# A change to a kernel

A Trainium2 kernel in Tile. Each change is traced through the code before it is run; then its result is given, and at the end why.

## The kernel

This version passes the check below.

~~~python
import math
from contextlib import ExitStack
import concourse.bass as bass
import concourse.tile as tile
from concourse import mybir
from concourse.masks import make_identity
from concourse._compat import with_exitstack
F32 = mybir.dt.float32
F32R = mybir.dt.float32r
F16 = mybir.dt.float16
BF16 = mybir.dt.bfloat16
AF = mybir.ActivationFunctionType
ALU = mybir.AluOpType
AX = mybir.AxisListType
PSUM = bass.MemoryType.PSUM
DRAM = bass.MemoryType.DRAM
P = 128
D = 512
S = 2048
DK = 256
NH = 8
DH = 32
BLK = 512
NBLK = S // BLK
NP = BLK // P
SB = 256
NSB = BLK // SB
PSB = SB // P
NS = 3
HI = 1000
XPRE_POOL = lambda b: b < 7
AHEAD = 3
RAMP = 12
LXP = 1
SK_POOL = lambda b: b < 7
CT_ACT = False
POOLMIX = lambda i, j: j == 1 and i > 0
BUF_GP = 1
BUF_OP = 1
BUF_XHP = 4
BUF_XNP = 1
BUF_XTP = 2
BUF_CTP = 2
BUF_QDP = 3
BUF_EVP = 3
BUF_MP = 2
PRI = dict(load=0, smax=0, expo=0, attv=0, outp=0, proj=0, stack=0, vproj=0, stats=0, mix=0, chain=-1000, raw=0)
LASTN = 1
LASTM = 3
YS = True
EARLY = 10
LAGS = (30,) * 8
NV = 2
MIXN = 2
MIXP = (3.25,)*4
MIXL = 1
HALF = 1
ORDER = "MeoaMgPlsMMvSMpOM"
BUF_W = 2
BUF_X1 = 2
BUF_PJ = 1
BUF_PH = 1
BUF_EP = 2
BUF_XPRE = 1
PSTEPS = (0,1,1,2)
SP0 = 1
CAP = 1.0
NORM0 = True
D_MH = 0
D_QD = 7
D_X1 = 0
D_OUT = 0
D_ST = 0
BUF_XP = 10
PE_MIX = ((), (), (), (), (0, 1, 2, 3), (0, 1, 2, 3), (0, 1, 2, 3), (1, 2, 3))
SPLITS = (1, 1, 1, 1, 1, 1, 1, 1)
CHAINS = ((0,), (1,), (2,), (3,), (4,), (5,), (6,), (7,))
BUF_SK = 2
PE_IN = ((), (), (), (), (), (), (), ())
HDP = 'xtp'
NM = 24
EPS_LN = 1e-5
EPS_RMS = 1.1920929e-07
ITERS = 50
SYNC = 10
TAU = 0.1
QK_CAP = 2048.0
M_UNIT = 16384.0
NEG = 32768.0
NEG_K = 16384.0
W_CAP = 4096.0
S_UNIT = 8.0
@with_exitstack
def gated_xattn_mhc_kernel(
    ctx: ExitStack,
    tc: tile.TileContext,
    x: bass.AP,
    xT: bass.AP,
    cx: bass.AP,
    mask: bass.AP,
    g_x: bass.AP,
    g_f: bass.AP,
    wqkT: bass.AP,
    bqk: bass.AP,
    wvT: bass.AP,
    bv: bass.AP,
    woT: bass.AP,
    bo: bass.AP,
    wmT: bass.AP,
    base: bass.AP,
    gate: bass.AP,
    wb: bass.AP,
    out: bass.AP,
):
    nc = tc.nc
    V, A, G, T, SY = nc.vector, nc.scalar, nc.gpsimd, nc.tensor, nc.sync
    B = x.shape[0]
    NTOT = B * NBLK
    const = ctx.enter_context(tc.tile_pool(name="const", bufs=1))
    dram = ctx.enter_context(tc.tile_pool(name="dram", bufs=1, space=DRAM))
    def ctile(shape, dt, name):
        return const.tile(shape, dt, tag=name, name=name)
    ident = ctile([P, P], F32, "ident")
    make_identity(nc, ident)
    sel = ctile([P, 32], F32, "sel")
    for g in range(4):
        V.tensor_copy(sel[32 * g : 32 * g + 32, :], ident[32 * g : 32 * g + 32, 32 * g : 32 * g + 32])
    eps_ln = ctile([P, 1], F32, "eps_ln")
    V.memset(eps_ln, EPS_LN)
    eps_rms = ctile([P, 1], F32, "eps_rms")
    V.memset(eps_rms, EPS_RMS)
    ident16 = ctile([P, P], F16, "ident16")
    V.tensor_copy(ident16, ident)
    onesb = ctile([P, P], F32, "onesb")
    V.memset(onesb, 1.0)
    WqkH = ctile([P, 4, 512], F16, "WqkH")
    WqkL = ctile([P, 4, 512], F16, "WqkL")
    Wv = ctile([P, 4, DK], F32, "Wv")
    WoH = ctile([P, 2, 512], F32R, "WoH")
    WoL = ctile([P, 2, 512], F32R, "WoL")
    WbH = ctile([P, 4, 512], F16, "WbH")
    WbL = ctile([P, 4, 512], F16, "WbL")
    Wm = ctile([P, 16, 32], F32, "Wm")
    wsum = ctile([P, NM], F32, "wsum")
    bqs = ctile([P, 4], F32, "bqs")
    bvc = ctile([P, 2], F32, "bvc")
    bor = ctile([3, 512], F32R, "bor")
    bo6 = ctile([P, 512], BF16, "bo6")
    MR = [ctile([P, BLK], BF16, f"MR{i}") for i in range(2)]
    cs3 = ctile([3, 2], F32, "cs3")
    base_t = ctile([P, NM], F32, "base_t")
    maskT = ctile([P, B * 16], F32, "maskT")
    esc = ctile([P, B * 16], F32, "esc")
    ebi = ctile([P, B * 16], F32, "ebi")
    kap = ctile([P, 1], F32, "kap")
    tgf = ctile([P, 1], F32, "tgf")
    sg = ctile([P, 2], F32, "sg")
    ibw = ctile([P, 1], F32, "ibw")
    eye4 = ctile([P, 16], F32, "eye4")
    blk = ctile([P, 32], F32, "blk")
    mrow_d = dram.tile([6, B * S], BF16, tag="mrow_d", name="mrow_d")
    mneg_d = dram.tile([1, B * S], F16, tag="mneg_d", name="mneg_d")
    brow_d = dram.tile([3, 512], F32, tag="brow_d", name="brow_d")
    QK = [ctile([99, 2, NH, SB], F16, f"QK{i}") for i in range(NS)]
    QS = [t[:, 0] for t in QK]
    KS = [t[:, 1] for t in QK]
    xp_ = ctx.enter_context(tc.tile_pool(name="xp", bufs=BUF_XP))
    ln0 = ctx.enter_context(tc.tile_pool(name="ln0", bufs=3))
    xsp = ctx.enter_context(tc.tile_pool(name="xsp", bufs=2))
    xnp = ctx.enter_context(tc.tile_pool(name="xnp", bufs=BUF_XNP))
    xhp = ctx.enter_context(tc.tile_pool(name="xhp", bufs=BUF_XHP))
    evp = ctx.enter_context(tc.tile_pool(name="evp", bufs=BUF_EVP))
    ctp = ctx.enter_context(tc.tile_pool(name="ctp", bufs=BUF_CTP))
    xtp = ctx.enter_context(tc.tile_pool(name="xtp", bufs=BUF_XTP))
    ep = ctx.enter_context(tc.tile_pool(name="ep", bufs=BUF_EP))
    mp = ctx.enter_context(tc.tile_pool(name="mp", bufs=BUF_MP))
    qdp = ctx.enter_context(tc.tile_pool(name="qdp", bufs=BUF_QDP, space=DRAM))
    ps_s = ctx.enter_context(tc.tile_pool(name="ps_s", bufs=2, space=PSUM))
    ps_p = ctx.enter_context(tc.tile_pool(name="ps_p", bufs=2, space=PSUM))
    ps_t = ctx.enter_context(tc.tile_pool(name="ps_t", bufs=2, space=PSUM))
    VF = [ctile([P, 2, DK], F32, f"VF{i}") for i in range(NV)]
    xtile = {}
    late = []
    live = [True]
    def defer(k, tag, fn):
        if k == 0:
            fn()
        else:
            late.append([k, fn, tag])
    def tick():
        for e in late:
            e[0] -= 1
        flush(lambda e: e[0] <= 0)
    def flush(which):
        for e in [e for e in late if which(e)]:
            late.remove(e)
            e[1]()
    rawx = {}
    nmean = {}
    rstd1 = {}
    nb1 = {}
    sq2 = {}
    x1s = {}
    G4 = {}
    ob = {}
    def load_x(n):
        b, k = divmod(n, NBLK)
        xtile[n] = []
        for c in (0, 2):
            t = xp_.tile([P, 2, BLK], F32, tag="xt", name="xt")
            SY.dma_start(t, x[b, c * P : (c + 2) * P, k * BLK : (k + 1) * BLK].rearrange("(c p) s -> p c s", p=P))
            xtile[n] += [t[:, 0], t[:, 1]]
    EXP_SET = "natural_log_exp_and_others"
    def rsqrt(pool, v, eps, n, name, nm=4):
        r = pool.tile([P, nm], F32, tag=f"{name}_r", name=f"{name}_r")[:, :n]
        A.activation(r, v, AF.Ln, bias=eps)
        A.activation(r, r, AF.Exp, scale=-0.5)
        t = pool.tile([P, nm], F32, tag=f"{name}_t", name=f"{name}_t")[:, :n]
        V.tensor_tensor(t, r, r, ALU.mult)
        u = pool.tile([P, nm], F32, tag=f"{name}_u", name=f"{name}_u")[:, :n]
        V.scalar_tensor_tensor(u, v, eps, t, ALU.add, ALU.mult)
        V.tensor_scalar(u, u, -0.5, 1.5, ALU.mult, ALU.add)
        V.tensor_tensor(r, r, u, ALU.mult)
        return r
    def finish_stats(b, nm, var):
        r = rsqrt(ln0, var, eps_ln, 4, "ln1")
        nb = ln0.tile([P, 4], F32, tag="nb1", name="nb1")
        V.tensor_tensor(nb, nm, r, ALU.mult)
        nmean[b], rstd1[b], nb1[b] = nm, r, nb
    last = {}
    qds = {}
    def proj(n):
        b, k = divmod(n, NBLK)
        xt = xtile[n]
        hs, ls = [], []
        for c in range(4):
            xn = xnp.tile([P, BLK], F32, tag="xn", name="xn")
            if n == 0 and c > 1:
                A.activation(xn, xt[c], AF.Identity, scale=rstd1[b][:, c : c + 1], bias=nb1[b][:, c : c + 1])
            else:
                G.tensor_scalar(xn, xt[c], rstd1[b][:, c : c + 1], nb1[b][:, c : c + 1], ALU.mult, ALU.add)
            h = xhp.tile([P, BLK], F16, tag="xh", name="xh")
            A.activation(h, xt[c], AF.Identity, scale=rstd1[b][:, c : c + 1], bias=nb1[b][:, c : c + 1])
            l = xhp.tile([P, BLK], F16, tag="xl", name="xl")
            (V if n == 0 and c > 1 else G).tensor_tensor(l, xn, h, ALU.subtract)
            hs.append(h)
            ls.append(l)
        if NORM0:
            yield
        qd = qdp.tile([2, 2, NSB, 2, P, SB], F16, tag="qd", name="qd")
        qds[n] = qd
        for m in range(4):
            ps = ps_p.tile([P, BLK], F32, tag="p", name="qk")
            ms = slice(m * P, (m + 1) * P)
            for c in range(4):
                T.matmul(ps, WqkH[:, c, ms], hs[c], start=(c == 0), stop=False)
                T.matmul(ps, WqkH[:, c, ms], ls[c], start=False, stop=False)
                mm = T.matmul(ps, WqkL[:, c, ms], hs[c], start=False, stop=(c == 3))
            ev = evp.tile([P, NSB, 2, SB], F16, tag="ev", name="ev")
            p2 = ps.rearrange("p (j s) -> p j s", j=NSB)
            hi, lo = (0, 1) if m < 2 else (1, 0)
            ae = A.activation(ev[:, :, hi, :], p2, AF.Identity, bias=bqs[:, m : m + 1])
            ve = V.scalar_tensor_tensor(ev[:, :, lo, :], p2, bqs[:, m : m + 1], ev[:, :, hi, :], ALU.add, ALU.subtract)
            defer(D_QD, "qd", lambda m=m, ev=ev: SY.dma_start(qd[m // 2, m % 2].rearrange("j t p s -> p (j t) s"), ev.rearrange("p j t s -> p (j t) s")))
            if n == LASTN and m == LASTM:
                last.update(pe=mm, act=ae, dve=ve)
            yield
    def stack(m):
        n, j = divmod(m, NSB)
        i = m % NS
        flush(lambda e: e[2] == "qd")
        qd = qds[n]
        SY.dma_start(
            QK[i][0 : 2 * DH].rearrange("q k (m h) s -> q (k m) (h s)", m=2),
            qd[:, :, j].rearrange("k m t (r h) s -> (t r) (k m) (h s)", r=DH),
        )
        for k in range(2):
            sd = SY.dma_start(
                QK[i][2 * DH : 3 * DH, k].rearrange("q (m h) s -> q m (h s)", m=2),
                qd[k, :, j, k].rearrange("m (r h) s -> r m (h s)", r=DH),
            )
        off = n * BLK + j * SB
        SY.dma_start(KS[i][96:97, :, :], mneg_d[:, off : off + SB].unsqueeze(1).broadcast_to([1, NH, SB]))
        last["st"] = sd
    cts = {}
    def ctload(i):
        b, p = divmod(i, 8)
        cts[i] = ctp.tile([P, 4, 2 * P], F32, tag="ct", name="ct")
        SY.dma_start(cts[i], cx[b, :, 2 * p * P : 2 * (p + 1) * P].rearrange("(c p) s -> p c s", p=P))
    def vproj(i):
        if i not in cts:
            ctload(i)
        ct = cts.pop(i)
        ps = ps_p.tile([P, 2, DK], F32, tag="p", name="vp")
        for h in range(2):
            for c in range(4):
                T.matmul(ps[:, h, :], ct[:, c, h * P : (h + 1) * P], Wv[:, c, :], start=(c == 0), stop=(c == 3))
        A.activation(VF[i % NV], ps, AF.Copy, scale=1.0 / S_UNIT)
    def smax(t):
        m, p = divmod(t, PSB)
        q, kk = QS[m % NS], KS[m % NS]
        sl = slice(p * P, (p + 1) * P)
        sc = ps_s.tile([P, NH, P], F32, tag="s", name="smax")
        for h in range(NH):
            T.matmul(sc[:, h, :], q[0:97, h, sl], kk[0:97, h, sl], start=True, stop=True)
        mx = sc[:, 0, 0:NH]
        V.tensor_reduce(mx, sc, AX.X, ALU.max)
        mq = mp.tile([P, 2, NH], F16, tag="mq", name="mq")
        V.tensor_scalar(mq[:, 0, :], mx, 1.0 / M_UNIT, None, ALU.mult)
        V.scalar_tensor_tensor(mq[:, 1, :], mx, 1.0 / M_UNIT, mq[:, 0, :], ALU.mult, ALU.subtract)
        mt = sc[0 : 2 * NH, 1, :].bitcast(F16)[:, 0:P]
        T.transpose(mt, mq.rearrange("p r h -> p (r h)"), ident16)
        mh = mp.tile([2 * NH, P], F16, tag="mh", name="mh")
        A.copy(mh, mt)
        def put():
            last["mh"] = SY.dma_start(q[97:99, :, sl], mh)
        defer(D_MH, t, put)
    with tc.tile_pool(name="set", bufs=1) as st:
        def stile(shape, dt, name, tag=None):
            return st.tile(shape, dt, tag=tag or name, name=name)
        def ptile(w, name):
            return ps_p.tile([P, BLK], F32, tag="p", name=name)[:, :w]
        def split3(parts, a, shape, name):
            left = stile(shape, F32, name)
            V.tensor_copy(parts[:, 0, :], a)
            V.tensor_tensor(left, a, parts[:, 0, :], ALU.subtract)
            V.tensor_copy(parts[:, 1, :], left)
            V.tensor_tensor(parts[:, 2, :], left, parts[:, 1, :], ALU.subtract)
        wq = stile([P, 4, 512], F32, "wq", "w4")
        SY.dma_start(wq, wqkT.rearrange("(c p) e -> p c e", p=P))
        gx = stile([P, 1], F32, "gx")
        A.dma_start(gx, g_x.partition_broadcast(P))
        gf = stile([P, 1], F32, "gf")
        A.dma_start(gf, g_f.partition_broadcast(P))
        gt = stile([P, 1], F32, "gt")
        A.dma_start(gt, gate.partition_broadcast(P))
        bb = stile([P, 512], F32, "bb")
        A.dma_start(bb, bqk.partition_broadcast(P))
        bcol = stile([P, 4], F32, "bcol")
        for m in range(4):
            A.dma_start(bcol[:, m : m + 1], bqk[m * P : (m + 1) * P].rearrange("(h r) -> r h", r=DH))
        mkt = stile([B * 16, P], F32, "mkt")
        A.dma_start(mkt, mask.rearrange("b (k w) -> (b k) w", w=P))
        for n in range(NBLK):
            load_x(n)
        SY.dma_start(Wv, wvT.rearrange("(c p) e -> p c e", p=P))
        ctload(0)
        SY.dma_start(bvc, bv.rearrange("(g p) -> p g", p=P))
        for val, rows in ((NEG, [t[96:97] for t in QS]), (-M_UNIT, [r for t in KS for r in (t[97:98], t[98:99])])):
            crow = stile([1, NH, SB], F16, f"crow{int(val)}")
            V.memset(crow, val)
            for r in rows:
                SY.dma_start(r, crow)
        tgx = stile([P, 1], F32, "tgx")
        A.activation(tgx, gx, AF.Tanh)
        A.activation(tgf, gf, AF.Tanh)
        A.activation(sg[:, 0:1], gt, AF.Sigmoid)
        A.activation(sg[:, 1:2], gt, AF.Sigmoid, scale=-1.0)
        tc.keep_in_program_order(A.preload_act_table_set(EXP_SET))
        V.memset(eye4, 0.0)
        for i in range(4):
            V.tensor_copy(eye4[:, 5 * i : 5 * i + 1], onesb[:, 0:1])
        V.tensor_reduce(blk, ident.rearrange("p (t j) -> p t j", j=4), AX.X, ALU.add)
        wab = stile([P, 4, 512], F32, "wab")
        V.scalar_tensor_tensor(wab, wq, -1.0, wq, ALU.mult, ALU.max)
        l1 = ptile(512, "l1")
        for c in range(4):
            T.matmul(l1, onesb, wab[:, c, :], start=(c == 0), stop=(c == 3))
        bab = stile([P, 512], F32, "bab")
        V.scalar_tensor_tensor(bab, bb, -1.0, bb, ALU.mult, ALU.max)
        V.scalar_tensor_tensor(bab, l1, math.sqrt(S), bab, ALU.mult, ALU.add)
        bmx = stile([P, 2], F32, "bmx")
        V.tensor_reduce(bmx, bab.rearrange("p (t e) -> p t e", t=2), AX.X, ALU.max)
        V.tensor_scalar(bmx, bmx, 1e-18, 1.0 / QK_CAP, ALU.max, ALU.mult)
        al = stile([P, 2], F32, "al")
        V.reciprocal(al, bmx)
        V.tensor_tensor(kap, bmx[:, 0:1], bmx[:, 1:2], ALU.mult)
        V.tensor_scalar(kap, kap, 1.0 / math.sqrt(DH), None, ALU.mult)
        for t in range(2):
            sl = slice(256 * t, 256 * t + 256)
            V.tensor_scalar(wq[:, :, sl], wq[:, :, sl], al[:, t : t + 1], None, ALU.mult)
        vw, vh, vl = (
            wq.rearrange("p c (m h r) -> p (c m) h r", h=4, r=DH),
            WqkH.rearrange("p c (m r h) -> p (c m) h r", h=4, r=DH),
            WqkL.rearrange("p c (m r h) -> p (c m) h r", h=4, r=DH),
        )
        A.copy(vh, vw)
        V.tensor_tensor(vl, vw, vh, ALU.subtract)
        for t in range(2):
            V.tensor_scalar(bqs[:, 2 * t : 2 * t + 2], bcol[:, 2 * t : 2 * t + 2], al[:, t : t + 1], None, ALU.mult)
        bns = stile([P, 4, NBLK, 6], F32, "bns")
        mv = stile([P, 4, 2], F32, "mv")
        for k in range(NBLK):
            for c in range(4):
                V.bn_stats(bns[:, c, k, :], xtile[k][c])
        for c in range(4):
            V.bn_aggr(mv[:, c, :], bns[:, c].rearrange("p k s -> p (k s)"))
        nm = ln0.tile([P, 4], F32, tag="nmean", name="nmean")
        V.tensor_scalar(nm, mv[:, :, 0], -1.0, None, ALU.mult)
        var0 = stile([P, 4], F32, "var0")
        V.tensor_copy(var0, mv[:, :, 1])
        finish_stats(0, nm, var0)
        on = stile([B * 16, P], F32, "on")
        V.tensor_scalar(on, mkt, 0.0, None, ALU.is_gt)
        ng = stile([B * 16, P], F16, "ng")
        V.tensor_scalar(ng, on, 1.0, NEG_K, ALU.subtract, ALU.mult)
        SY.dma_start(mneg_d.rearrange("o (k w) -> (o k) w", w=P), ng)
        vproj(0)
        for _ in proj(0):
            pass
        stack(0)
        sd_ = [last["st"]]
        mh = stile([B * 16, 3, P], BF16, "mh")
        split3(mh, mkt, [B * 16, P], "mks")
        for r, t in enumerate((0, 0, 1, 0, 1, 2)):
            SY.dma_start(mrow_d[r : r + 1, :].rearrange("o (k w) -> (o k) w", w=P), mh[:, t, :])
        mT = ptile(B * 16, "mT")
        T.transpose(mT, mkt, ident[: B * 16, : B * 16])
        V.tensor_copy(maskT, mT)
        onT = stile([P, B * 16], F32, "onT")
        V.tensor_scalar(onT, maskT, 0.0, None, ALU.is_gt)
        anp = ptile(B * 16, "anp")
        T.matmul(anp, onesb, onT, start=True, stop=True)
        any_ = stile([P, B * 16], F32, "any_")
        V.tensor_scalar(any_, anp, 0.0, None, ALU.is_gt)
        V.tensor_scalar(esc, onT, kap, None, ALU.mult)
        V.tensor_tensor(ebi, onT, any_, ALU.subtract)
        V.tensor_scalar(ebi, ebi, 1e9, None, ALU.mult)
        for t in range(2):
            smax(t)
        with tc.issue_after(sd_[0].ins):
            load_x(NBLK)
        ctload(1)
        pj = proj(1)
        for _ in range(4 if NORM0 else 3):
            next(pj)
        stack(1)
        with ExitStack() as behind:
            for i in last.values():
                behind.enter_context(tc.issue_after(i.ins))
            wo = stile([P, 2, 512], F32, "wo", "w2")
            SY.dma_start(wo, woT.rearrange("(c p) d -> p c d", p=P))
            V.tensor_scalar(wo, wo, tgx, None, ALU.mult)
            A.copy(WoH, wo)
            V.tensor_tensor(WoL, wo, WoH.bitcast(F32), ALU.subtract)
            bo32 = stile([1, 512], F32, "bo32")
            SY.dma_start(bo32, bo.rearrange("(o e) -> o e", o=1))
            V.tensor_scalar(bo32, bo32, tgx[0:1, :], None, ALU.mult)
            boh = stile([1, 2, 512], F32R, "boh")
            V.tensor_copy(boh[:, 0, :], bo32)
            V.tensor_tensor(boh[:, 1, :], bo32, boh[:, 0, :].bitcast(F32), ALU.subtract)
            for t, r in ((0, 0), (1, 1), (0, 2)):
                SY.dma_start(brow_d[r : r + 1, :], boh[:, t, :].bitcast(F32))
            SY.dma_start(bor.bitcast(F32), brow_d)
            bo3 = stile([1, 3, 512], BF16, "bo3")
            split3(bo3, bo32, [1, 512], "bos")
            for t in [bo6] + MR:
                V.memset(t, 0.0)
            for r, t in enumerate((0, 1, 0, 2, 1, 0)):
                SY.dma_start(bo6[r : r + 1, :], bo3[:, t, :])
            V.memset(Wm, 0.0)
            V.memset(Wm[:, :, NM : NM + 1], 1.0)
            SY.dma_start(Wm[:, :, 0:NM], wmT.rearrange("(c p) m -> p c m", p=P))
            ws = ps_t.tile([P, BLK], F32, tag="t", name="ws")
            for k in range(16):
                T.matmul(ws[:, 0:32], onesb, Wm[:, k, :], start=(k == 0), stop=(k == 15))
            A.copy(wsum, ws[:, :NM])
            SY.dma_start(base_t, base.partition_broadcast(P))
            V.memset(cs3[:, 0:1], 1.0)
            V.tensor_copy(cs3[:, 1:2], ident[0:3, 2:3])
            V.tensor_tensor(cs3[:, 0:1], cs3[:, 0:1], cs3[:, 1:2], ALU.subtract)
            wbr = stile([P, 4, 512], F32, "wbr", "w4")
            SY.dma_start(wbr, wb.rearrange("(c p) e -> p c e", p=P))
            wmx = stile([P, 1], F32, "wmx")
            V.tensor_reduce(wmx, wbr.rearrange("p c e -> p (c e)"), AX.X, ALU.max, apply_absolute_value=True)
            wms = ps_t.tile([P, BLK], F32, tag="t", name="wms")[:, 0:1]
            T.matmul(wms, onesb, wmx, start=True, stop=True)
            V.tensor_scalar(ibw, wms, 1e-18, 1.0 / W_CAP, ALU.max, ALU.mult)
            sbw = stile([P, 1], F32, "sbw")
            V.reciprocal(sbw, ibw)
            V.tensor_scalar(wbr, wbr, sbw, None, ALU.mult)
            A.copy(WbH, wbr)
            V.tensor_tensor(WbL, wbr, WbH, ALU.subtract)
    lnp = ctx.enter_context(tc.tile_pool(name="lnp", bufs=3))
    op_ = ctx.enter_context(tc.tile_pool(name="op", bufs=BUF_OP))
    gp = ctx.enter_context(tc.tile_pool(name="gp", bufs=BUF_GP))
    fp = ctx.enter_context(tc.tile_pool(name="fp", bufs=2))
    f1 = ctx.enter_context(tc.tile_pool(name="f1", bufs=1))
    skp = ctx.enter_context(tc.tile_pool(name="skp", bufs=2))
    x1d = ctx.enter_context(tc.tile_pool(name="x1d", bufs=8, space=DRAM))
    mdp = ctx.enter_context(tc.tile_pool(name="mdp", bufs=4, space=DRAM))
    def stats(b):
        lgs = xsp.tile([P, 512], F32, tag="lgs", name="lgs", bufs=1)
        for q4 in range(5):
            if q4 > 0:
                flush(lambda e: e[2] == "st")
                lg = ps_t.tile([P, 512], F32, tag="t", name="lgx")
                for g in range(4):
                    T.matmul(lg[32 * g : 32 * g + 32, :], Wm[:, 4 * q4 - 4 + g, :], xts[g // 2][:, g % 2], start=True, stop=True)
                if q4 == 1:
                    V.tensor_copy(lgs, lg)
                else:
                    V.tensor_tensor(lgs, lg, lgs, ALU.add)
            if q4 < 4:
                xts = []
                def ld(q4=q4, xts=xts):
                    for g in range(2):
                        xt_ = xtp.tile([P, 2, 512], F32, tag="xTt", name="xTt")
                        k = 4 * q4 + 2 * g
                        SY.dma_start(xt_, xT[b, k * P : (k + 2) * P, :].rearrange("(g p) d -> p g d", p=P))
                        xts.append(xt_)
                defer(D_ST, "st", ld)
                yield 1
        rp = ps_t.tile([P, 4, 32], F32, tag="t", name="rawp")
        for c in range(4):
            T.matmul(rp[:, c, :], lgs[:, c * P : (c + 1) * P], sel, start=True, stop=True)
        rw = lnp.tile([P, 4, 32], F32, tag="rawx", name="rawx")
        V.tensor_copy(rw, rp)
        rawx[b] = rw
        if b == 0:
            return
        nm = ln0.tile([P, 4], F32, tag="nmean", name="nmean")
        V.tensor_scalar(nm, rw[:, :, NM], -1.0 / S, None, ALU.mult)
        yield 1
        sq = lnp.tile([P, 4, 2], F32, tag="sq1", name="sq1")
        xs = None
        for i in range(9):
            now = xs
            if i < 8:
                xs = xtp.tile([P, 2, BLK], F32, tag="xTt", name="xs")
                c, k = divmod(i, 2)
                SY.dma_start(xs.rearrange("p k s -> p (k s)"), x[b, c * P : (c + 1) * P, 2 * k * BLK : 2 * (k + 1) * BLK])
            if i > 0:
                c, k = divmod(i - 1, 2)
                A.activation(now, now, AF.Square, bias=nm[:, c : c + 1], accum_out=sq[:, c, k : k + 1])
            if b > 1 or i % 3 == 2:
                yield 1
        var = lnp.tile([P, 4], F32, tag="var1", name="var1")
        V.tensor_reduce(var, sq, AX.X, ALU.add)
        V.tensor_scalar(var, var, 1.0 / S, None, ALU.mult)
        finish_stats(b, nm, var)
        yield 1
    es = {}
    def expo(t):
        flush(lambda e: e[2] == t)
        m, p = divmod(t, PSB)
        q, kk = QS[m % NS], KS[m % NS]
        sl = slice(p * P, (p + 1) * P)
        sc = ps_s.tile([P, NH, P], F32, tag="s", name="sT")
        for h in range(NH):
            T.matmul(sc[:, h, :], kk[0:99, h, sl], q[0:99, h, sl], start=True, stop=True)
        e32 = ep.tile([P, NH, P], F32, tag="e32", name="e32")
        A.activation(e32, sc, AF.Exp, bias=ebi[:, t : t + 1], scale=esc[:, t : t + 1])
        es[t] = e32
    def attv(t):
        n, p = divmod(t, NP)
        if p == 0:
            ob[n] = op_.tile([P, 2, BLK], F32, tag="o", name="o")
        o = ob[n]
        e32 = es.pop(t)
        e4 = e32.rearrange("p (g h) s -> p h g s", g=2)
        us = ps_t.tile([P, 2, 2, P], F32, tag="t", name="u")
        vf = VF[t // 2 % NV][:, t % 2]
        for h in range(4):
            T.matmul(us[32 * h : 32 * h + 32, 1], onesb[:, 0:32], e4[:, h], start=True, stop=True)
        for g in range(2):
            for h in range(4):
                c = 32 * (4 * g + h)
                T.matmul(us[32 * h : 32 * h + 32, 0, g, :], vf[:, c : c + 32], e4[:, h, g], start=True, stop=True)
        r = mp.tile([P, 2, P], F32, tag="rc", name="rc")
        A.activation(r, us[:, 1], AF.Ln, scale=1.0 / S_UNIT)
        A.activation(r, r, AF.Exp, scale=-1.0)
        V.tensor_tensor(o[:, :, p * P : (p + 1) * P], us[:, 0], r, ALU.mult)
    def outp(n):
        b, k = divmod(n, NBLK)
        o = ob.pop(n)
        for g in range(2):
            gi = A.activation(o[:, g], o[:, g], AF.Gelu, bias=bvc[:, g : g + 1])
        with tc.issue_after(gi.ins), tc.high_priority():
            A.preload_act_table_set(EXP_SET)
        mb = gp.tile([P, BLK], F32, tag="mb", name="mb")
        SY.dma_start(mb, mask[b, k * BLK : (k + 1) * BLK].partition_broadcast(P))
        G.tensor_tensor(o, o, mb.unsqueeze(1).broadcast_to([P, 2, BLK]), ALU.mult)
        j0 = n * NP
        gt_ = op_.tile([P, NP, DK + 1], F32, tag="gT", name="gT")
        G.tensor_copy(gt_[:, :, DK], maskT[:, j0 : j0 + NP])
        yield
        for q in range(2):
            pt = ps_t.tile([P, 2, 2, P], F32, tag="t", name="gTp")
            for j in range(2):
                for e in range(2):
                    T.transpose(pt[:, j, e, :], o[:, e, (2 * q + j) * P : (2 * q + j + 1) * P], ident)
            V.tensor_copy(gt_[:, 2 * q : 2 * q + 2, 0:DK], pt.rearrange("p j e s -> p j (e s)"))
        g4 = ps_t.tile([P, DK + 1], F32, tag="t", name="g4")
        for p in range(NP):
            T.matmul(g4[32 * p : 32 * p + 32, :], Wm[:, k * NP + p, :], gt_[:, p, :], start=True, stop=True)
        if k == 0:
            g4s = lnp.tile([P, DK + 1], F32, tag="g4s", name="g4s", bufs=2)
            V.tensor_copy(g4s, g4)
            G4[b] = g4s
        else:
            V.tensor_tensor(G4[b], g4, G4[b], ALU.add)
        mr = MR[n % 2]
        SY.dma_start(mr[0:6, :], mrow_d[:, n * BLK : (n + 1) * BLK])
        gh = gp.tile([P, 2, BLK], F32R, tag="gh", name="gh")
        A.copy(gh, o)
        gl = gp.tile([P, 2, BLK], F32R, tag="gl", name="gl")
        G.tensor_tensor(gl, o, gh.bitcast(F32), ALU.subtract)
        if k == 0:
            sq2[b] = lnp.tile([P, 4, NBLK], F32, tag="sq2", name="sq2")
            x1s[b] = x1d.tile([D, S], F32, tag="x1s", name="x1s")
        xt = xtile.pop(n)
        yield
        for c in range(4):
            ps = ps_p.tile([P, BLK], F32, tag="p", name="op")
            cs = slice(c * P, (c + 1) * P)
            for e in range(2):
                T.matmul(ps, WoH[:, e, cs], gh[:, e], start=(e == 0), stop=False)
                T.matmul(ps, WoH[:, e, cs], gl[:, e], start=False, stop=False)
                T.matmul(ps, WoL[:, e, cs], gh[:, e], start=False, stop=False)
            T.matmul(ps, bo6[:, cs], mr, start=False, stop=True)
            V.tensor_tensor(xt[c], ps, xt[c], ALU.add)
            jk = fp.tile([P, BLK], BF16, tag="ph", name="junk2", bufs=BUF_PH)
            A.activation(jk, xt[c], AF.Square, bias=nmean[b][:, c : c + 1], accum_out=sq2[b][:, c, k : k + 1])
            defer(D_X1, "x1", lambda cs=cs, c=c: SY.dma_start(x1s[b][cs, k * BLK : (k + 1) * BLK], xt[c]))
            yield
    raws = {}
    def rawmap(b):
        gtp = ps_t.tile([P, 3, 32], F32, tag="t", name="gtp")
        for e in range(2):
            T.matmul(gtp[:, e, :], G4[b][:, e * P : (e + 1) * P], sel, start=True, stop=True)
        T.matmul(gtp[0:3, 2, :], G4[b][:, DK : DK + 1].broadcast_to([P, 3]), sel, start=True, stop=True)
        gth = f1.tile([P, 2, 32], F32R, tag="gth", name="gth")
        V.tensor_copy(gth, gtp[:, 0:2, :])
        gtl = f1.tile([P, 2, 32], F32R, tag="gtl", name="gtl")
        V.tensor_tensor(gtl, gtp[:, 0:2, :], gth.bitcast(F32), ALU.subtract)
        ch3 = f1.tile([3, 32], F32R, tag="ch3", name="ch3")
        V.tensor_copy(ch3, gtp[0:3, 2, :])
        cl3 = f1.tile([3, 32], F32, tag="cl3", name="cl3")
        V.tensor_tensor(cl3, gtp[0:3, 2, :], ch3.bitcast(F32), ALU.subtract)
        V.tensor_scalar(cl3, cl3, cs3[:, 1:2], None, ALU.mult)
        c3 = f1.tile([3, 32], F32R, tag="c3", name="c3")
        V.scalar_tensor_tensor(c3, ch3.bitcast(F32), cs3[:, 0:1], cl3, ALU.mult, ALU.add)
        la = ps_t.tile([32, 512], F32, tag="t", name="la")
        for e in range(2):
            T.matmul(la, gth[:, e, :], WoH[:, e, :], start=(e == 0), stop=False)
            T.matmul(la, gth[:, e, :], WoL[:, e, :], start=False, stop=False)
            T.matmul(la, gtl[:, e, :], WoH[:, e, :], start=False, stop=False)
        T.matmul(la, c3, bor, start=False, stop=True)
        las = ep.tile([P, 512], F32, tag="eh", name="las", bufs=1)[0:32, :]
        A.copy(las, la)
        lt = ps_t.tile([P, 4, 32], F32, tag="t", name="lt")
        for c in range(4):
            T.transpose(lt[:, c, :], las[:, c * P : (c + 1) * P], ident[:32, :32])
        rw = lnp.tile([P, 4, 34], F32, tag="raw", name="raw")
        V.tensor_tensor(rw[:, :, 0:32], lt, rawx[b], ALU.add)
        V.tensor_reduce(rw[:, :, 32], sq2[b], AX.X, ALU.add)
        V.tensor_copy(rw[:, :, 33], nmean[b])
        raws[b] = rw
    NTM = 4 * max(len(c) for c in CHAINS)
    def ffn(bs):
        NT = 4 * len(bs)
        b = bs[-1]
        pe_mix = [PE_MIX[q - B] or PE_IN[q - B] for q in bs]
        tg = ""
        split = SPLITS[b - B]
        raw = f1.tile([P, NTM, 34], F32, tag="raw" + tg, name="raw", bufs=1)[:, :NT]
        for j, q in enumerate(bs):
            V.tensor_copy(raw[:, 4 * j : 4 * j + 4], raws.pop(q))
        sqv, m1 = raw[:, :, 32], raw[:, :, 33]
        def tl(n, name, shape=None):
            keep = name in ("Et", "sm", "pre", "prc", "post")
            bufs = 3 if keep else BUF_SK if name in ("L", "E", "W", "rt", "nmn", "mean") else 1
            return skp.tile([P, NTM] if shape else [P, NTM, n], F32, tag=name + tg, name=name, bufs=bufs)[:, :NT]
        mean = tl(1, "mean", [P, NT])
        V.tensor_scalar(mean, raw[:, :, NM], 1.0 / S, None, ALU.mult)
        dm = tl(1, "dm", [P, NT])
        V.tensor_tensor(dm, mean, m1, ALU.add)
        V.tensor_tensor(dm, dm, dm, ALU.mult)
        var = tl(1, "var", [P, NT])
        V.scalar_tensor_tensor(var, sqv, 1.0 / S, dm, ALU.mult, ALU.subtract)
        V.tensor_scalar(var, var, 0.0, None, ALU.max)
        rstd = rsqrt(skp, var, eps_ln, NT, "ln2" + tg, NTM)
        ms = tl(1, "ms", [P, NT])
        V.tensor_tensor(ms, rstd, rstd, ALU.mult)
        V.tensor_tensor(ms, ms, var, ALU.mult)
        rrms = rsqrt(skp, ms, eps_rms, NT, "rms" + tg, NTM)
        sc_ = tl(1, "sc_", [P, NT])
        V.tensor_tensor(sc_, rrms, rstd, ALU.mult)
        def bc(t, n):
            return t.unsqueeze(2).broadcast_to([P, NT, n])
        lg = tl(NM, "lg")
        V.tensor_tensor(lg, bc(mean, NM), wsum.unsqueeze(1).broadcast_to([P, NT, NM]), ALU.mult)
        V.tensor_tensor(lg, raw[:, :, 0:NM], lg, ALU.subtract)
        V.tensor_tensor(lg, lg, bc(sc_, NM), ALU.mult)
        V.tensor_tensor(lg, lg, base_t.unsqueeze(1).broadcast_to([P, NT, NM]), ALU.add)
        pp = lg[:, :, 16:24].rearrange("p n (w j) -> p n w j", j=4)
        mx = tl(2, "mx2")
        mxb = mx.unsqueeze(3).broadcast_to([P, NT, 2, 4])
        V.tensor_reduce(mx, pp, AX.X, ALU.max)
        hp = tl(8, "hp")
        hp4 = hp.rearrange("p n (w j) -> p n w j", j=4)
        b4 = lambda t: t.unsqueeze(2).broadcast_to([P, t.shape[1], 4])
        V.tensor_tensor(hp4, pp, mxb, ALU.subtract)
        A.activation(hp, hp, AF.Exp)
        V.tensor_reduce(mx, hp4, AX.X, ALU.add)
        V.reciprocal(mx, mx)
        V.tensor_tensor(hp4, hp4, mxb, ALU.mult)
        rt = tl(1, "rt", [P, NT])
        V.tensor_scalar(rt, rstd, tgf, None, ALU.mult)
        nmn = tl(1, "nmn", [P, NT])
        V.tensor_scalar(nmn, mean, -1.0, None, ALU.mult)
        pre = tl(4, "pre")
        V.tensor_tensor(pre, hp[:, :, 0:4], bc(rstd, 4), ALU.mult)
        prc = tl(1, "prc", [P, NT])
        V.tensor_reduce(prc, pre, AX.X, ALU.add)
        V.tensor_tensor(prc, prc, nmn, ALU.mult)
        post = tl(4, "post")
        V.tensor_scalar(post, hp[:, :, 4:8], tgf, ibw, ALU.mult, ALU.mult)
        recs = [None] * len(bs)
        for j, q in enumerate(bs):
            if not pe_mix[j]:
                continue
            h = slice(4 * j, 4 * j + 4)
            rc = skp.tile([P, 4, 4, 4], F32, tag="rcd", name="rcd", bufs=1)
            b4_ = lambda t: t[:, h].unsqueeze(2).broadcast_to([P, 4, 4])
            V.tensor_copy(rc[:, :, :, 0], pre[:, h])
            V.tensor_copy(rc[:, :, :, 1], b4_(nmn))
            V.tensor_copy(rc[:, :, :, 2], b4_(mean))
            V.tensor_copy(rc[:, :, :, 3], b4_(mean))
            rd = mdp.tile([512, 16], F32, tag="rd", name="rd")
            SY.dma_start(rd.rearrange("(n p) (j r) -> p n j r", p=P, r=4), rc)
            recs[j] = skp.tile([P, 16, 4], F32, tag="rec", name="rec", bufs=4)
            SY.dma_start(recs[j], rd.rearrange("(q t) (j r) -> (t j) q r", t=32, r=4))
        L = tl(16, "L")
        V.tensor_scalar(L, lg[:, :, 0:16], 1.0 / TAU, None, ALU.mult)
        E = tl(16, "E")
        sm = tl(4, "sm")
        rows = L.rearrange("p n (i j) -> p (n i) j", j=4)
        erow = E.rearrange("p n (i j) -> p (n i) j", j=4)
        smf = sm.rearrange("p n i -> p (n i)")
        L4 = L.rearrange("p n (i j) -> p n i j", j=4)
        E4 = E.rearrange("p n (i j) -> p n i j", j=4)
        colb = sm.unsqueeze(2).broadcast_to([P, NT, 4, 4])
        for ax in range(2):
            V.tensor_reduce(sm if ax else smf, rows if ax == 0 else L4.rearrange("p n i j -> p n j i"), AX.X, ALU.max)
            if ax == 0:
                V.tensor_tensor(rows, rows, b4(smf), ALU.subtract)
            else:
                V.tensor_tensor(L4, L4, colb, ALU.subtract)
            A.activation(E, L, AF.Exp)
            if ax == 0:
                V.tensor_reduce(smf, erow, AX.X, ALU.add)
            else:
                V.tensor_reduce(sm, E4.rearrange("p n i j -> p n j i"), AX.X, ALU.add)
            A.activation(sm, sm, AF.Ln)
            if ax == 0:
                V.tensor_tensor(rows, rows, b4(smf), ALU.subtract)
            else:
                V.tensor_tensor(L4, L4, colb, ALU.subtract)
        W = tl(16, "W")
        W4 = W.rearrange("p n (i j) -> p n i j", j=4)
        uv = skp.tile([P, 2, NTM, 4], F32, tag="uv", name="uv", bufs=2)[:, :, :NT]
        ub = uv[:, 0].unsqueeze(3).broadcast_to([P, NT, 4, 4])
        vb = uv[:, 1].unsqueeze(2).broadcast_to([P, NT, 4, 4])
        parts = [slice(k * NT // split, (k + 1) * NT // split) for k in range(split)]
        done = 1
        while done < ITERS:
            for h in parts:
                A.activation(E[:, h], L[:, h], AF.Exp)
            sweeps = min(SYNC, ITERS - done)
            for s_ in range(sweeps):
                for h in parts if s_ > 0 else ():
                    (G if SK_POOL(b - B + 8) else V).tensor_tensor(W4[:, h], E4[:, h], vb[:, h], ALU.mult)
                for h in parts:
                    V.tensor_reduce(sm[:, h], W4[:, h] if s_ else E4[:, h], AX.X, ALU.add)
                for h in parts:
                    V.reciprocal(uv[:, 0, h], sm[:, h])
                for h in parts:
                    (G if SK_POOL(b - B + 8) else V).tensor_tensor(W4[:, h], E4[:, h], ub[:, h], ALU.mult)
                for h in parts:
                    V.tensor_reduce(sm[:, h], W4[:, h].rearrange("p n i j -> p n j i"), AX.X, ALU.add)
                for h in parts:
                    V.reciprocal(uv[:, 1, h], sm[:, h])
            done += sweeps
            if done < ITERS:
                for h in parts:
                    A.activation(uv[:, :, h], uv[:, :, h], AF.Ln)
                for h in parts:
                    V.tensor_tensor(L4[:, h], L4[:, h], ub[:, h], ALU.add)
                    V.tensor_tensor(L4[:, h], L4[:, h], vb[:, h], ALU.add)
        for h in parts:
            V.tensor_tensor(E4[:, h], W4[:, h], vb[:, h], ALU.mult)
        V.tensor_scalar(E, E, sg[:, 0:1], None, ALU.mult)
        V.scalar_tensor_tensor(E, eye4.unsqueeze(1).broadcast_to([P, NT, 16]), sg[:, 1:2], E, ALU.mult, ALU.add)
        V.tensor_reduce(smf, erow, AX.X, ALU.add)
        V.tensor_tensor(sm, sm, bc(rt, 4), ALU.mult)
        V.tensor_tensor(sm, sm, bc(nmn, 4), ALU.mult)
        V.tensor_tensor(E, E, bc(rt, 16), ALU.mult)
        Et = tl(16, "Et")
        V.tensor_tensor(
            Et.rearrange("p n (j i) -> p n j i", i=4),
            E4.rearrange("p n i j -> p n j i"),
            eye4.rearrange("p (i j) -> p i j", j=4).unsqueeze(1).broadcast_to([P, NT, 4, 4]),
            ALU.add,
        )
        res = []
        for j, q in enumerate(bs):
            h = slice(4 * j, 4 * j + 4)
            HR = None
            if pe_mix[j]:
                hd = mdp.tile([512, 16], F32, tag="hd", name="hd")
                SY.dma_start(hd.rearrange("(n p) k -> p n k", p=P), Et[:, h])
                HR = skp.tile([P, 16, 4], F32, tag="HR", name="HR", bufs=4)
                SY.dma_start(HR, hd.rearrange("(q t) (j i) -> (t j) q i", t=32, i=4))
            res.append((Et[:, h], sm[:, h], pre[:, h], prc[:, h], post[:, h], recs[j], HR))
        return res
    def mix(b, maps):
        E, cst, pre, prc, post, rec, HR = maps
        for c in range(4):
            if c in PE_IN[b - B]:
                yield from mixp(b, c, maps, True)
            elif c not in PE_MIX[b - B]:
                yield from mixv(b, c, maps)
    def branch(pt, ph, pl, y):
        A.copy(ph, pt)
        V.tensor_tensor(pl, pt, ph, ALU.subtract)
        yield 1
        for e in range(4):
            T.matmul(y, ph[:, e, :], WbH[:, e, :], start=(e == 0), stop=False)
            T.matmul(y, ph[:, e, :], WbL[:, e, :], start=False, stop=False)
            T.matmul(y, pl[:, e, :], WbH[:, e, :], start=False, stop=(e == 3))
    def mixv(b, n, maps):
        E, cst, pre, prc, post, rec, HR = maps
        x1 = []
        for j in (0, 2):
            t = fp.tile([P, 2, 512], F32, tag="x1", name="x1", bufs=BUF_X1)
            SY.dma_start(t.rearrange("p j e -> p (j e)"), x1s[b][n * P : (n + 1) * P, 512 * j : 512 * j + 1024])
            x1 += [t[:, 0], t[:, 1]]
        for _ in range(MIXL):
            yield 1
        xp = fp.tile([P, 512], F32, tag="xpre", name="xpre", bufs=BUF_XPRE)
        A.activation(xp, x1[0], AF.Identity, scale=pre[:, n, 0:1], bias=prc[:, n : n + 1])
        for j in range(1, 4):
            if XPRE_POOL(b):
                pj = fp.tile([P, 512], F32, tag="pj", name="pj", bufs=BUF_PJ)
                A.activation(pj, x1[j], AF.Copy, scale=pre[:, n, j : j + 1])
                G.tensor_tensor(xp, xp, pj, ALU.add)
            else:
                V.scalar_tensor_tensor(xp, x1[j], pre[:, n, j : j + 1], xp, ALU.mult, ALU.add)
            yield 1
        pt = ps_t.tile([P, 4, P], F32, tag="t", name="xpT")
        for e in range(4):
            T.transpose(pt[:, e, :], xp[:, e * P : (e + 1) * P], ident)
        y = ps_t.tile([P, 512], F32, tag="t", name="y")
        ph = fp.tile([P, 4, P], F16, tag="ph", name="ph", bufs=BUF_PH)
        pl = fp.tile([P, 4, P], F16, tag="pl", name="pl", bufs=BUF_PH)
        for r in branch(pt, ph, pl, y):
            yield r
        if YS:
            A.copy(xp, y)
            y = xp
        for i in range(4):
            w = fp.tile([P, 512], F32, tag="w", name="w", bufs=BUF_W)
            A.activation(w, x1[0], AF.Identity, scale=E[:, n, i : i + 1], bias=cst[:, n, i : i + 1])
            for j in range(1, 4):
                if POOLMIX(i, j):
                    pj = fp.tile([P, 512], F32, tag="pj", name="pj2", bufs=BUF_PJ)
                    A.activation(pj, x1[j], AF.Copy, scale=E[:, n, 4 * j + i : 4 * j + i + 1])
                    G.tensor_tensor(w, w, pj, ALU.add)
                else:
                    V.scalar_tensor_tensor(w, x1[j], E[:, n, 4 * j + i : 4 * j + i + 1], w, ALU.mult, ALU.add)
                if j == HALF:
                    yield 1
            V.scalar_tensor_tensor(w, y, post[:, n, i : i + 1], w, ALU.mult, ALU.add)
            defer(D_OUT if live[0] else 0, "out", lambda i=i, w=w: SY.dma_start(out[b, n * P : (n + 1) * P, 512 * i : 512 * i + 512], w))
            yield 1
    def mixp(b, n, maps, inp=False):
        E, cst, pre, prc, post, rec, HR = maps
        rows = x1s[b].rearrange("d (j e) -> (d j) e", j=4)
        orow = out[b].rearrange("d (j e) -> (d j) e", j=4)
        PD = f1.tile([P, 4, 32], F32, tag="PD", name="PD", bufs=2)
        G.tensor_tensor(PD, blk.unsqueeze(1).broadcast_to([P, 4, 32]), rec[:, 4 * n : 4 * n + 4, 0:1].broadcast_to([P, 4, 32]), ALU.mult)
        xc = []
        xo = xp_.tile([P, 2, 512], F32, tag="xt", name="xo")
        xps = (ps_t if inp else ps_p).tile([P, 512], F32, tag="t" if inp else "p", name="xpp")
        for g in range(4):
            q = 4 * n + g
            if g % 2 == 0:
                t2 = xp_.tile([P, 2, 512], F32, tag="xt", name="xc")
                SY.dma_start(t2, rows[q * P : (q + 2) * P, :].rearrange("(g p) s -> p g s", p=P))
            t = t2[:, g % 2]
            A.activation(t, t, AF.Identity, bias=rec[:, q, 1:2])
            T.matmul(xps[32 * g : 32 * g + 32, :], PD[:, g, :], t, start=True, stop=True)
            xc.append(t)
        xs = xo[:, 0]
        A.copy(xs, xps)
        yield 1
        pt = (ps_t if inp else ps_p).tile([P, 4, P], F32, tag="t" if inp else "p", name="xpT")
        for e in range(4):
            T.transpose(pt[:, e, :], xs[:, e * P : (e + 1) * P], ident)
        y = ps_t.tile([P, 512], F32, tag="t", name="yp")
        if inp:
            ph = fp.tile([P, 4, P], F16, tag="ph", name="ph", bufs=BUF_PH)
            pl = fp.tile([P, 4, P], F16, tag="pl", name="pl", bufs=BUF_PH)
        else:
            ph = xhp.tile([P, 4, P], F16, tag="xh", name="phb")
            pl = xhp.tile([P, 4, P], F16, tag="xl", name="plb")
        for r in branch(pt, ph, pl, y):
            yield r
        ys = xo[:, 1]
        A.copy(ys, y)
        yield 1
        qh = xtp.tile([P, 2, 512], F32, tag="xTt", name="QD")
        QD = qh[:, 0].rearrange("p (t i) -> p t i", i=4)
        HD = qh[:, 1].rearrange("p (g t i) -> p g t i", g=4, i=4)
        G.tensor_tensor(QD, ident.unsqueeze(2).broadcast_to([P, P, 4]), post[:, n, :].unsqueeze(1).broadcast_to([P, P, 4]), ALU.mult)
        G.tensor_tensor(
            HD,
            blk.unsqueeze(1).unsqueeze(3).broadcast_to([P, 4, 32, 4]),
            HR[:, 4 * n : 4 * n + 4, :].unsqueeze(2).broadcast_to([P, 4, 32, 4]),
            ALU.mult,
        )
        pw = None if inp else [ps_s.tile([P, 2, 512], F32, tag="s", name="mx") for _ in range(2)]
        for g in range(4):
            q = 4 * n + g
            ps = ps_t.tile([P, 512], F32, tag="t", name="mx1") if inp else pw[g // 2][:, g % 2]
            T.matmul(ps, QD[:, 32 * g : 32 * g + 32].rearrange("p t i -> p (t i)"), ys, start=True, stop=False)
            T.matmul(ps, HD[:, g].rearrange("p t i -> p (t i)"), xc[g], start=False, stop=True)
            w = fp.tile([P, 512], F32, tag="w", name="w", bufs=BUF_W) if inp else ep.tile([P, 512], F32, tag="eh" if g % 2 else "e32", name="wp", bufs=1 if g % 2 else BUF_EP)
            A.activation(w, ps, AF.Identity, bias=rec[:, q, 2:3])
            A.dma_start(orow[q * P : (q + 1) * P, :], w)
            yield 1
    NT_ = NTOT * NP
    mixq, tailq = [], []
    def run(gen, steps=None):
        for _ in gen:
            pass
    for t in range(2, AHEAD):
        smax(t)
    def at(name, fn, *args):
        p0 = tc.cur_priority
        tc.cur_priority = p0 + PRI[name]
        r = fn(*args)
        tc.cur_priority = p0 + tc.cur_priority - p0 - PRI[name]
        return r
    og = None
    sgens = []
    credit = [0.0]
    def mixstep(i, t):
        tick()
        credit[0] = min(credit[0] + MIXP[t % 4] / ORDER.count("M"), CAP + MIXP[t % 4])
        while credit[0] >= 1 and mixq and t >= mixq[0][0]:
            credit[0] -= 1
            if at("mix", next, mixq[0][1], 0) == 0:
                mixq.pop(0)
    pj_ = [pj]
    def act(c, t):
        n, p = divmod(t, NP)
        live_ = t < NT_
        if c == "M":
            mixstep(0, t)
        elif c == "e" and live_:
            at("expo", expo, t)
        elif c == "o" and p == 1 and n >= 1:
            at("outp", next, og_[0])
        elif c == "a" and 1 <= t <= NT_:
            at("attv", attv, t - 1)
        elif c == "g" and p == 0 and n >= 1:
            og_[0] = outp(n - 1)
            at("outp", next, og_[0])
        elif c == "P" and live_ and n + 1 < NTOT:
            if p == 0:
                at("proj", run, pj_[0])
            if (SP0 == 0 or n == 0) and p == 0:
                at("stack", stack, NSB * (n + 1))
            if p == 2:
                at("stack", stack, NSB * (n + 1) + 1)
        elif c == "l" and live_:
            if p == LXP and n > 1 and n + 3 < NTOT:
                with tc.issue_after(last["mh"].ins):
                    load_x(n + 3)
        elif c == "s" and live_:
            lead = AHEAD + (t >= RAMP)
            for t2 in (t + AHEAD, t + lead) if t == RAMP else (t + lead,):
                if t2 < NT_:
                    at("smax", smax, t2)
        elif c == "v" and live_:
            if t + 2 < NT_ and t % 2 == 0:
                at("vproj", vproj, t // 2 + 1)
            if t + 3 < NT_ and t % 2 == 1:
                ctload(t // 2 + 2)
        elif c == "S" and live_:
            if t == 0 and B > 1:
                sgens.append(stats(1))
            if t == min(8, NT_ - 6):
                sgens.append(stats(0))
            b2 = (t + EARLY) // 16 + 1
            if (t + EARLY) % 16 == 0 and 2 <= b2 < B:
                sgens.append(stats(b2))
            with tc.issue_after(last["st"].ins) if t == 0 else ExitStack():
                sgens[:] = [g for g in sgens if at("stats", next, g, 0) == 1]
        elif c == "p" and live_:
            if p == (0 if NORM0 else 1) and n + 2 < NTOT:
                pj_[0] = proj(n + 2)
                if NORM0:
                    next(pj_[0])
            if p != 0:
                for _ in range(PSTEPS[p]):
                    at("proj", next, pj_[0], None)
            if SP0 and p == 3 and n + 2 < NTOT:
                at("proj", run, pj_[0])
                at("stack", stack, NSB * (n + 2))
        elif c == "O":
            if p >= 2 and n >= 1:
                at("outp", next, og_[0], None)
                at("outp", next, og_[0], None)
            if n >= 1 and p == 3:
                at("outp", run, og_[0])
                bb_, kk_ = divmod(n - 1, NBLK)
                if kk_ == NBLK - 1:
                    at("raw", rawmap, bb_)
                    p0 = tc.cur_priority
                    for grp in CHAINS:
                        if grp[-1] == bb_ - B + 8:
                            grp = [q + B - 8 for q in grp if q + B - 8 >= 0]
                            res = at("chain", ffn, grp)
                            for q, maps in zip(grp, res):
                                mixq.append((t + LAGS[bb_], mix(q, maps)))
                                for c_ in PE_MIX[q - B]:
                                    tailq.append(mixp(q, c_, maps))
                    tc.cur_priority = p0
    og_ = [None]
    for t in range(NT_ + NP):
        for c in ORDER:
            act(c, t)
    while late:
        tick()
    live[0] = False
    nl = len(tailq) - len(PE_MIX[-1])
    def tailp():
        for m in tailq[:nl]:
            yield from m
        for m in tailq[nl:]:
            for _ in range(3):
                next(m)
                yield 1
    def together(gens):
        while gens:
            gens = [g for g in gens if next(g, 0) == 1]
    together([(m for _, g in mixq[:-1] for m in g), tailp()])
    together([mixq[-1][1], (r for m in tailq[nl:] for r in m)])
def _layout(inputs):
    import numpy as np
    a = {k: np.asarray(v) for k, v in inputs.items()}
    c = np.ascontiguousarray
    f = "L0_ffn_"
    t = "L0_xattn_"
    return {
        "x": c(a["x"]),
        "xT": c(a["x"].transpose(0, 2, 1)),
        "cx": c(a["ctx_4096"]),
        "mask": c(a["mask_Bx1x4096_ff1"].reshape(a["x"].shape[0], -1)),
        "g_x": c(a["g_xattn"]),
        "g_f": c(a["g_ffn"]),
        "wqkT": c(np.concatenate([a[t + "Wq"], a[t + "Wk"]], 0).T),
        "bqk": c(np.concatenate([a[t + "bq"], a[t + "bk"]], 0)),
        "wvT": c(a[t + "Wv"].T),
        "bv": c(a[t + "bv"]),
        "woT": c(a[t + "Wo"].T),
        "bo": c(a[t + "bo"]),
        "wmT": c(np.concatenate([a[f + "W_res"], a[f + "W_pre"], a[f + "W_post"]], 0).T),
        "base": c(np.concatenate([a[f + "H_res_base"].reshape(-1), a[f + "H_pre_base"], a[f + "H_post_base"]], 0)),
        "gate": c(a[f + "gate"]),
        "wb": c(a[f + "W_branch"]),
    }
def kernel(**inputs):
    import numpy as _np
    import concourse.bacc as _bacc
    import concourse.tile as _tile
    from concourse import mybir as _mybir
    from concourse.bass_utils import run_bass_kernel_spmd as _run
    nc = _bacc.Bacc("TRN2", target_bir_lowering=False, num_devices=1)
    arrays, args = {}, []
    for name, a in _layout(inputs).items():
        arrays[f"in_{name}_dram"] = a
        args.append(nc.dram_tensor(f"in_{name}_dram", a.shape, _mybir.dt.from_np(a.dtype), kind="ExternalInput").ap())
    shape = tuple(_np.asarray(inputs["x"]).shape)
    args.append(nc.dram_tensor("out_0_dram", shape, _mybir.dt.from_np(_np.dtype("float32")), kind="ExternalOutput").ap())
    with _tile.TileContext(nc, schedule_with_timeline_sim=True) as tc:
        gated_xattn_mhc_kernel(tc, *args)
    r = _run(nc, [arrays], core_ids=[0])
    return r.results[0]["out_0_dram"]
~~~

## The check

Each version is built for the chip and then run in the instruction-level simulator with its race detector on. The run must end, and the outputs must be finite and agree with the reference within bounds. A version can fail by a data race, a semaphore race, a deadlock, NaN or inf, wrong values, a read of memory that it has not written, or a refusal by the build. The simulator fills memory that was never written with NaN and refuses most reads of bytes that still belong to an earlier tile. Tile gives a tile its slot at its first write; tiles of one tag take their slots in the order in which the code first writes them, while other ready work may be reordered; a deadlock over slots is found when the kernel is built. The race detector takes semaphore waits and drains, with what follows from them, as order. Queue order serves between TensorE's matmuls and transposes, except in the row-tile case below; on another engine it does not order a compute instruction's write after an earlier compute instruction's read, whatever the distance. It also counts as data races, when nothing orders them, two engines on one PSUM bank and 32-partition quadrant, reads included; two matmuls from different row tiles of one tiling mode into one bank and quadrant; and two Pool instructions in which different Q7 cores both read or both write the same 16 partitions, the cores being counted from each operand's start partition. A wait on an engine's compute instruction covers its earlier compute instructions. Most reads of SBUF or PSUM bytes last written under another tensor's name are refused, padding included.

## Change 1, to the kernel above

~~~diff
--- before.py
+++ after.py
@@ -30,6 +30,8 @@
 HI = 1000
 XPRE_POOL = lambda b: b < 7
 AHEAD = 3
+T0 = 116
+TSTEPS = 3
 RAMP = 12
 LXP = 1
 SK_POOL = lambda b: b < 7
@@ -927,7 +929,7 @@
             ps = ps_t.tile([P, 512], F32, tag="t", name="mx1") if inp else pw[g // 2][:, g % 2]
             T.matmul(ps, QD[:, 32 * g : 32 * g + 32].rearrange("p t i -> p (t i)"), ys, start=True, stop=False)
             T.matmul(ps, HD[:, g].rearrange("p t i -> p (t i)"), xc[g], start=False, stop=True)
-            w = fp.tile([P, 512], F32, tag="w", name="w", bufs=BUF_W) if inp else ep.tile([P, 512], F32, tag="eh" if g % 2 else "e32", name="wp", bufs=1 if g % 2 else BUF_EP)
+            w = fp.tile([P, 512], F32, tag="w", name="wq", bufs=BUF_W) if inp or live[0] else ep.tile([P, 512], F32, tag="eh" if g % 2 else "e32", name="wp", bufs=1 if g % 2 else BUF_EP)
             A.activation(w, ps, AF.Identity, bias=rec[:, q, 2:3])
             A.dma_start(orow[q * P : (q + 1) * P, :], w)
             yield 1
@@ -954,12 +956,24 @@
             credit[0] -= 1
             if at("mix", next, mixq[0][1], 0) == 0:
                 mixq.pop(0)
+    tcur, tcred = [], [0.0]
+    def tailstep(t):
+        tcred[0] += TSTEPS / ORDER.count("M") if t >= T0 else 0
+        while tcred[0] >= 1:
+            tcred[0] -= 1
+            if not tcur:
+                if not tailq:
+                    return
+                tcur.append(tailq.pop(0))
+            if at("mix", next, tcur[0], 0) == 0:
+                tcur.pop()
     pj_ = [pj]
     def act(c, t):
         n, p = divmod(t, NP)
         live_ = t < NT_
         if c == "M":
             mixstep(0, t)
+            tailstep(t)
         elif c == "e" and live_:
             at("expo", expo, t)
         elif c == "o" and p == 1 and n >= 1:
@@ -1039,7 +1053,7 @@
     live[0] = False
     nl = len(tailq) - len(PE_MIX[-1])
     def tailp():
-        for m in tailq[:nl]:
+        for m in tcur + tailq[:nl]:
             yield from m
         for m in tailq[nl:]:
             for _ in range(3):
~~~

### Trace

1. The diff, hunk by hunk.
 - Constants: `T0 = 116` and `TSTEPS = 3`, used only by `tailstep`.
 - `mixp`: while `live[0]` holds, `w` comes from `fp` tag "w" (BUF_W 2), not `ep` tags "e32"/"eh".
 - New `tailstep`, called at each "M" after `mixstep`. It pulls `mixp` generators from `tailq` inside the main loop. Touched: `xp_` "xt" (10 slots), `ps_p` "p" (2), `ps_t` "t" (2), `ps_s` "s" (2), `xhp` "xh"/"xl" (4 each), `xtp` "xTt" (2), `f1` "PD" (2) and `fp` "w".
 - `tailp` walks `tcur + tailq[:nl]`, to finish a generator left half run.

2. When does `tailq` have entries? The constants (8 entries of `CHAINS`, T0 near the end) fit B = 8, so NTOT = 32 and NT_ = 128. `ffn` for batch b runs at "O" with n-1 = 4b+3 and p = 3. That gives t = 83 for b=4, 99 for b=5, 115 for b=6 and 131 for b=7. At t=116 `tailq` holds 12 generators, none of them from b=7. The names they read (`rec`, `HR`, `post`, `blk`) were all written by `ffn` or setup, in earlier code.

3. Do the x1s rows exist before `mixp` reads them? `rows = x1s[b]` for b = 4..6 was stored by `outp` up to n=27, whose last call is at t=115, before `rawmap(6)`. These are earlier instructions on tracked DRAM tiles, so the reads are ordered after them.

4. Step counts. ORDER "MeoaMgPlsMMvSMpOM" has six M, so `tcred` gains 0.5 per call. The first `next` comes at t=116 on the second M, just before "g". Sixteen values of t (116..131) give 96 calls and 48 nexts. `mixp` yields once after `xs`, once in `branch`, once after `ys` and four times in the g loop, so with the ending one it takes 8 nexts. Six generators finish and `tcur` is empty at the end. `nl` = 6 + 3 - 3 = 6, so nothing is skipped or repeated.

5. The "w" slots. `mixv` holds one w across its yield at `j == HALF`; the `mixp` w is written, sent by `A.dma_start(orow[...], w)` and done within one step. Two live at most against BUF_W 2. Same shape, same tag. This closes.

6. The "s" slots. `pw[0]` takes its slot at the g=0 matmul and is held to the g=1 read, across yields. `pw[1]` takes its slot only at g=2, after `pw[0]`'s last read. `smax` and `expo` each use their tile within one call, so at most one foreign tile is live with one `pw`: 2 of 2. Throughput suffers, but slots suffice.

7. The "xt" slots: do three more tiles fit beside the loads? `load_x` takes two tiles per n: `for c in (0, 2): t = xp_.tile(... tag="xt" ...)`. Each stays live until `outp(n)` has run `V.tensor_tensor(xt[c], ps, xt[c], ALU.add)`, the Square and the store.
 - The last load is at n=28, p=1 (t=113), `load_x(31)`. Live then: n = 27, 28, 29, 30, 31, which is 10 tiles, all of BUF_XP.
 - `outp(27)` finishes at t=115. So at t=116 live are 28, 29, 30, 31: 8 tiles.
 - `outp(28)` starts at "g" of t=116. Its c=0 and c=1 parts come at "O" of t=118, c=2 and c=3 at t=119. None of the 8 tiles is released by any code before t=118.
 - The first `mixp` step at t=116 writes `t2` at g=0 (9th tile), `t2` at g=2 (10th), then `A.copy(xs, xps)` with `xs = xo[:, 0]`, the first write of `xo`. That is the 11th tile.
 The two `t2` tiles are in `xc` and are read by the late `T.matmul(ps, HD[:, g]..., xc[g], ...)`, which comes after `ys`, itself in `xo[:, 1]`. Neither can be released before `xo` has a slot.

8. Can reordering rescue it, by running `outp(28)` ahead of `A.copy(xs, xps)`? To free a tile of n=28, `outp(28)` must write `ps = ps_p.tile(... tag="p", name="op")`. Tag "p" tiles are first written in code order. Before that one stands the `mixp` tile `pt`, `ps_p` tag "p", coded in the second `mixp` step, on the fourth M of t=116. Its first write is `T.transpose(pt[:, e, :], xs[...], ident)`, which reads `xs`, so it waits for `A.copy(xs, xps)`. The `op` tile at t=118 stands behind `pt`. `xps` also keeps one of the two "p" slots until that copy reads it.
 The cycle is: `xo` needs an "xt" slot; the slots are held by n = 28..31 and by `xc`; n=28 needs the `op` matmuls; `op` needs `pt` first; `pt` needs `xo`. The tiles of 29..31 are released by still later `outp` calls, behind the same "p" order.

9. Could another holder of "xt" leave? `mixv` takes its inputs from `fp` tag "x1", not `xp_`. No earlier `mixp` exists, as `tailq` is first consumed at t=116. So the ten holders are exactly those counted, and no schedule frees one.

10. Remaining tags, briefly. In "xh"/"xl" the `mixp` `ph`/`pl` add one each; `proj(31)` was finished by t=119 at the latest and its four stay held inside the generator, which may be a second squeeze, but step 7 comes first. "xTt" takes one `QD` tile for part of a generator; `stats` for the last batch began at t=102, so it adds no earlier fault. The Trainium skill states that GpSimd cannot touch PSUM ("PSUM — Partial Sum Buffer"); `mixp`'s Pool operands `PD`, `QD`, `HD`, `ident`, `post`, `blk`, `rec` and `HR` are all SBUF, so no refusal arises there.

11. Weighing. The arithmetic and dependencies of the moved work are sound, and the counts of step 4 close. The "xt" demand of 11 against 10 at t=116, closed into a cycle by the order of tag "p", holds on every schedule. The forecast is a deadlock over slots found while the kernel is built, before any simulation could show a race or a wrong value.

Verdict before the run: it deadlocks (chance of passing: 4 in 100).

### Result

The version deadlocked.

~~~text
DeadlockException: Deadlock detected!
Tile QD_17448 (needed by I-17449, InstTensorTensor from kernel.py::919) is waiting for a slot of tag 'xTt' of pool 'xtp' (bufs=2); all of that tag's slots are held by QD_16889, QD_17200.
Tile gT_17249 (needed by I-17250, InstTensorCopy from kernel.py::588) is waiting for a slot of tag 'gT' (without tag= or offset=, a tile's tag is its name) of pool 'op' (bufs=1); all of that tag's slots are held by gT_16758.
Tile xn_16803 (needed by I-16804, InstTensorScalarPtr from kernel.py::243) is waiting for a slot of tag 'xn' (without tag= or offset=, a tile's tag is its name) of pool 'xnp' (bufs=1); all of that tag's slots are held by xn_16797.
Tile ct_17135 (needed by I-17136, InstDMACopy from kernel.py::291) is waiting for a slot of tag 'ct' (without tag= or offset=, a tile's tag is its name) of pool 'ctp' (bufs=2); all of that tag's slots are held by ct_16205, ct_16921.
Tile mb_17626 (needed by I-17627, InstDMACopy from kernel.py::584) is waiting for a slot of tag 'mb' (without tag= or offset=, a tile's tag is its name) of pool 'gp' (bufs=1); all of that tag's slots are held by mb_17246.
Tile xo_16737 (needed by I-16751, InstTensorCopy from kernel.py::899) is waiting for a slot of tag 'xt' of pool 'xp' (bufs=10); all of that tag's slots are held by xc_16739, xc_16745, xt_14641, xt_14643, xt_15102, xt_15104, xt_15563, xt_15565, xt_16020, xt_16022.
Tile PD_17606 (needed by I-17607, InstTensorTensor from kernel.py::885) is waiting for a slot of tag 'PD' (without tag= or offset=, a tile's tag is its name) of pool 'f1' (bufs=2); all of that tag's slots are held by PD_17050, PD_17357.
If the tiles on a line above must be live at the same time, raise bufs= for their tag or give some of them another tag.
  line 1104, in kernel: with _tile.TileContext(nc, schedule_with_timeline_sim=True) as tc:
~~~

## Trying a fix

Steps 7 and 8 found this fault: `xo_16737` waits for the eleventh "xt" slot, with ten held by `xc_16739`, `xc_16745` and eight `xt` tiles. Starting after `outp(28)` frees two tiles and also avoids `proj(31)`'s four "xh"/"xl" tiles, which a larger `BUF_XP` would not.

~~~diff
--- before.py
+++ after.py
@@ -31,5 +31,5 @@
 XPRE_POOL = lambda b: b < 7
 AHEAD = 3
-T0 = 116
+T0 = 120
 TSTEPS = 3
 RAMP = 12
~~~

At t=120 batches 29 to 31 hold six "xt" tiles and one `mixp` adds three: nine of ten. `proj(31)` ended at t=119. Twelve values of t give 36 nexts: four generators finish and the fifth stops after g=0, holding `pw[0]` and `QD`. `tailp` resumes it through `tcur`, with `nl` 10 - 3 = 7. The remaining risk is that switch of `w` tags in mid-generator, or a race hidden by the build failure; both look small. Chance of passing: 87 in 100.

The patched version passed the check.

The run confirms that a start at t=120 fits the slots; it was not made on a chip. The patch cures the fault and gives up part of the overlap: four generators and half of a fifth run in the loop, against six planned. "batches 29 to 31" is false: these are blocks n, all of batch 7. That "xh"/"xl" would block a start at t=116 with a larger `BUF_XP` was not tested.

## Why change 1 failed

The deciding rule comes from the check's text: a slot is given at first write, in code order within a tag, so when every holder's release depends on the waiting tile, through data or through that order, none ever leaves. Before the change, every `mixp` ran after the main loop. By then `outp` had consumed all x tiles, and the "xt" tiles of the generators had the pool to themselves: three for each one that `tailp` runs through, and nine of the ten for the last three, which it starts side by side.

On a chip. The build stops while the instructions are being ordered, so no program exists and nothing reaches a chip.

The trace in hindsight. Steps 7 and 8 decided it and hold.

Step 10 is false in "`stats` for the last batch began at t=102". `stats(7)` needs (t+10)//16+1 = 7 with t+10 divisible by 16, so it begins at t=86; its 15 yields put its end at t=101. The fault does not depend on this.

Step 2 infers B = 8, since the input shape is not printed; the eight xt holders agree with it.

The "xh"/"xl" squeeze of step 10 is not settled by these results. In the patched version `mixp` starts after `proj(31)` has ended, so the two do not meet in code order.

To carry over. When a late phase is moved into a loop that shares its pool tags, count the live tiles of each tag at every moved step. Where a tag runs out, check whether the code that would free a slot waits for the moved work, through data or because it first writes a tile of another shared tag behind it.
